# A change to a kernel

A Trainium2 kernel in raw Bass. Each change is traced through the code before it is run; then its result is given, and at the end why.

## The reference

~~~python
import numpy as np
import jax
import jax.numpy as jnp
def _softmax(x, axis=-1):
    return jax.nn.softmax(x, axis=axis)
def _gelu(x):
    return jax.nn.gelu(x, approximate=True)
def _silu(x):
    return jax.nn.silu(x)
def _sigmoid(x):
    return jax.nn.sigmoid(x)
def _layernorm(x, axis=-1, eps=1e-05):
    m = jnp.mean(x, axis=axis, keepdims=True)
    v = jnp.var(x, axis=axis, keepdims=True)
    return (x - m) / jnp.sqrt(v + eps)
def _scatter_add(tgt, idx, src, axis=0):
    return tgt.at[idx].add(src)
def _segment_sum(src, seg, n):
    return jax.ops.segment_sum(src, seg, n)
kernel_name = 'mk_adaln_d1_jaxref_r8_8dd2cb'
def setup_inputs(seed: int=0):
    np.random.seed(seed)
    _w = jnp.asarray
    def _L0_attn_setup():
        import jax, jax.numpy as jnp
        import numpy as np
        WINDOWP = 64
        LN_EPS = 1e-05
        def _layer_norm(y, g, b):
            mu = jnp.mean(y, axis=-1, keepdims=True)
            var = jnp.mean((y - mu) ** 2, axis=-1, keepdims=True)
            return (y - mu) * jax.lax.rsqrt(var + LN_EPS) * g + b
        key = jax.random.key(seed)
        ks = jax.random.split(key, 4)
        B, T, D = (8, 256, 128)
        feature = jax.random.normal(ks[0], (B, T, D), dtype=jnp.float32)
        wq_w = jax.random.normal(ks[1], (D, D), dtype=jnp.float32) * 0.02
        wq_b = jnp.zeros((D,), dtype=jnp.float32)
        w2_w = jax.random.normal(ks[2], (D,), dtype=jnp.float32) * 0.02
        w2_b = jnp.zeros((1,), dtype=jnp.float32)
        ln_g = jnp.ones((D,), dtype=jnp.float32)
        ln_b = jnp.zeros((D,), dtype=jnp.float32)
        return {'feature': feature, 'wq_w': wq_w, 'wq_b': wq_b, 'w2_w': w2_w, 'w2_b': w2_b, 'ln_g': ln_g, 'ln_b': ln_b}
    _L0_attn_in = _L0_attn_setup()
    def _L0_ffn_setup():
        import jax, jax.numpy as jnp
        import numpy as np
        D_MODEL = 128
        D_FF = 512
        NUM_EXPERTS = 8
        TOP_K = 2
        BATCH = 4
        SEQ = 256
        key = jax.random.key(seed)
        ks = jax.random.split(key, 8)
        s = 0.02
        x = jax.random.normal(ks[0], (BATCH, SEQ, D_MODEL), dtype=jnp.float32)
        router_w = jax.random.normal(ks[1], (D_MODEL, NUM_EXPERTS), dtype=jnp.float32) * s
        router_b = jnp.zeros((NUM_EXPERTS,), dtype=jnp.float32)
        W1 = jax.random.normal(ks[2], (NUM_EXPERTS, D_MODEL, D_FF), dtype=jnp.float32) * s
        b1 = jnp.zeros((NUM_EXPERTS, D_FF), dtype=jnp.float32)
        W2 = jax.random.normal(ks[3], (NUM_EXPERTS, D_FF, D_MODEL), dtype=jnp.float32) * s
        b2 = jnp.zeros((NUM_EXPERTS, D_MODEL), dtype=jnp.float32)
        return {'x': x, 'router_w': router_w, 'router_b': router_b, 'W1': W1, 'b1': b1, 'W2': W2, 'b2': b2}
    _L0_ffn_in = _L0_ffn_setup()
    _L0_c = _w((lambda *s: np.random.randn(*s).astype(np.float32) * 0.05)(32, 128))
    _L0_wmod = _w((lambda *s: np.random.randn(*s).astype(np.float32) * 0.05)(128, 6 * 128) * 128 ** (-0.5))
    _d = {'L0_attn_feature': _L0_attn_in['feature'], 'L0_attn_wq_w': _L0_attn_in['wq_w'], 'L0_attn_wq_b': _L0_attn_in['wq_b'], 'L0_attn_w2_w': _L0_attn_in['w2_w'], 'L0_attn_w2_b': _L0_attn_in['w2_b'], 'L0_attn_ln_g': _L0_attn_in['ln_g'], 'L0_attn_ln_b': _L0_attn_in['ln_b'], 'L0_ffn_router_w': _L0_ffn_in['router_w'], 'L0_ffn_router_b': _L0_ffn_in['router_b'], 'L0_ffn_W1': _L0_ffn_in['W1'], 'L0_ffn_b1': _L0_ffn_in['b1'], 'L0_ffn_W2': _L0_ffn_in['W2'], 'L0_ffn_b2': _L0_ffn_in['b2'], 'L0_c': _L0_c, 'L0_wmod': _L0_wmod}
    _x0 = _d['L0_attn_feature']
    _d['L0_attn_feature'] = jax.random.normal(jax.random.fold_in(jax.random.key(seed), 1), (32, 256, 128), dtype=_x0.dtype)
    del _x0
    return _d
def reference(L0_attn_feature, L0_attn_wq_w, L0_attn_wq_b, L0_attn_w2_w, L0_attn_w2_b, L0_attn_ln_g, L0_attn_ln_b, L0_ffn_router_w, L0_ffn_router_b, L0_ffn_W1, L0_ffn_b1, L0_ffn_W2, L0_ffn_b2, L0_c, L0_wmod):
    def _L0_attn_ref(feature, wq_w, wq_b, w2_w, w2_b, ln_g, ln_b):
        import jax, jax.numpy as jnp
        import numpy as np
        WINDOWP = 64
        LN_EPS = 1e-05
        def _layer_norm(y, g, b):
            mu = jnp.mean(y, axis=-1, keepdims=True)
            var = jnp.mean((y - mu) ** 2, axis=-1, keepdims=True)
            return (y - mu) * jax.lax.rsqrt(var + LN_EPS) * g + b
        B, T, D = feature.shape
        W = WINDOWP
        q_local = feature @ wq_w + wq_b
        init_buf = feature[:, :W, :]
        def step(buf, q_i):
            ki = jnp.concatenate([buf, jnp.zeros((B, 1, D), feature.dtype)], axis=1)
            scores = jnp.einsum('bwd,d->bw', q_i[:, None, :] * ki, w2_w) + w2_b[0]
            alpha = jax.nn.softmax(scores, axis=1)
            v_i = jnp.einsum('bwd,bw->bd', ki, alpha)
            new_buf = jnp.concatenate([buf[:, 1:, :], v_i[:, None, :]], axis=1)
            return (new_buf, v_i)
        qs = jnp.transpose(q_local[:, W:, :], (1, 0, 2))
        _, vs = jax.lax.scan(step, init_buf, qs)
        v_local = jnp.concatenate([feature[:, :W, :], jnp.transpose(vs, (1, 0, 2))], axis=1)
        y = jnp.tanh(v_local) * feature + feature
        return _layer_norm(y, ln_g, ln_b)
    def _L0_ffn_ref(x, router_w, router_b, W1, b1, W2, b2):
        import jax, jax.numpy as jnp
        import numpy as np
        D_MODEL = 128
        D_FF = 512
        NUM_EXPERTS = 8
        TOP_K = 2
        BATCH = 4
        SEQ = 256
        logits = jnp.einsum('bsd,de->bse', x, router_w) + router_b
        topk_scores, topk_idx = jax.lax.top_k(logits, TOP_K)
        topk_gates = jax.nn.softmax(topk_scores, axis=-1)
        onehot = jax.nn.one_hot(topk_idx, NUM_EXPERTS, dtype=x.dtype)
        combine = jnp.einsum('bsk,bske->bse', topk_gates, onehot)
        combine_e = jnp.moveaxis(combine, -1, 0)
        def expert_step(acc, params):
            w1, bb1, w2, bb2, c = params
            h = jax.nn.relu(jnp.einsum('bsd,df->bsf', x, w1) + bb1)
            y = jnp.einsum('bsf,fd->bsd', h, w2) + bb2
            return (acc + y * c[..., None], None)
        out, _ = jax.lax.scan(expert_step, jnp.zeros_like(x), (W1, b1, W2, b2, combine_e))
        return out
    x = L0_attn_feature
    mod = (_silu(L0_c) @ L0_wmod).reshape(L0_c.shape[0], 6, 1, -1)
    sa, ca, ga, sb, cb, gb = (mod[:, 0], mod[:, 1], mod[:, 2], mod[:, 3], mod[:, 4], mod[:, 5])
    ga = (2 * (ga >= 0) - 1) * jnp.maximum(jnp.abs(ga), 0.25)
    gb = (2 * (gb >= 0) - 1) * jnp.maximum(jnp.abs(gb), 0.25)
    h = _layernorm(x, axis=-1) * (1 + ca) + sa
    x = x + ga * _L0_attn_ref(h, L0_attn_wq_w, L0_attn_wq_b, L0_attn_w2_w, L0_attn_w2_b, L0_attn_ln_g, L0_attn_ln_b)
    h = _layernorm(x, axis=-1) * (1 + cb) + sb
    x = x + gb * _L0_ffn_ref(h, L0_ffn_router_w, L0_ffn_router_b, L0_ffn_W1, L0_ffn_b1, L0_ffn_W2, L0_ffn_b2)
    return x
_drawn_inputs = setup_inputs
def setup_inputs(seed=0):
    import zlib
    import numpy as np
    out = dict(_drawn_inputs(seed))
    spreads = {'L0_attn_wq_b': (0.0, 0.8),
     'L0_attn_ln_g': (1.0, 0.2),
     'L0_attn_ln_b': (0.0, 0.309),
     'L0_ffn_router_b': (0.0, 0.682),
     'L0_ffn_b1': (0.0, 0.8),
     'L0_ffn_b2': (0.0, 0.477)}
    factors = {'L0_attn_wq_w': 8.0,
     'L0_attn_w2_w': 8.0,
     'L0_ffn_router_w': 3.053,
     'L0_ffn_W1': 5.411,
     'L0_ffn_W2': 4.244}
    for name, (base, spread) in spreads.items():
        noise = np.random.default_rng([zlib.crc32(name.encode()), seed]).standard_normal(out[name].shape)
        drawn = base * np.exp(spread * noise) if base else spread * noise
        out[name] = jnp.asarray(drawn.astype(out[name].dtype))
    for name, factor in factors.items():
        out[name] = (out[name] * factor).astype(out[name].dtype)
    return out
~~~

## The kernel

This version passes the check below. Parts that the changes do not touch are left out, as marked.

~~~python
from contextlib import ExitStack
import concourse.bass as bass
from concourse import mybir
F32 = mybir.dt.float32
I32 = mybir.dt.int32
U32 = mybir.dt.uint32
ALU = mybir.AluOpType
ACT = mybir.ActivationFunctionType
AX = mybir.AxisListType
B, T, D = 32, 256, 128
W = 64
TB = 16
NBLK = T // TB
NSLOT = W // TB
G, GB = 4, B // 4
E, F = 8, 512
# ... lines 17 to 19 left out
NROWT = NBLK * G
NSCAN = NBLK - NSLOT
# ... lines 22 to 28 left out
CHUNKS = ((0, 6, 56), (6, 4, 42), (10, 3, 32), (13, 3, 32))
# ... lines 30 to 33 left out
MAXT = max(c[2] for c in CHUNKS)
# ... lines 35 to 44 left out
def _streams():
    tile, uses = 0, [0] * RING
    plan = [(("seg", n), c, k, s1 - s0) for n, (s0, s1, c, k, _) in enumerate(SEGMENTS) if k]
    plan += [(("tail", n), c, k, 1) for n, (c, k, _) in enumerate(TAIL)]
    for key, c, k, times in plan:
# ... lines 50 to 56 left out
    for key, c, k, times in plan:
# ... lines 58 to 69 left out
def adaln_block_kernel(nc, feature, wq_w, wq_b, w2_w, w2_b, ln_g, ln_b, router_w, router_b,
# ... lines 71 to 73 left out
    with ExitStack() as ctx:
# ... lines 75 to 84 left out
        x_sb = sb("x_sb", [128, NBLK, G, D])
        h_T = sb("h_T", [128, NBLK, TOK])
# ... lines 87 to 91 left out
        score = sb("score", [128, GB, W])
        coef = score[:, :, :].rearrange("p b k -> p (b k)").rearrange("p (l c) -> p l c", c=Q32)
        prob = score
# ... lines 95 to 104 left out
        mask = sb("mask", [128, NSLOT, W])
# ... lines 106 to 117 left out
        y_T = sb("y_T", [128, 512])
        z_sb = sb("z_sb", [128, G, D])
        h2_row = sb("h2_row", [128, G, D])
        h2_T = y_T
# ... lines 122 to 129 left out
        minus1 = sb("minus1", [128, G])
        mv_all = sb("mv_all", [128, NROWT, 2])
        rstd_all = sb("rstd_all", [128, NROWT])
        rt = sb("rt", [128, 6, G * E])
        logit, eq1, key1, logit2, eq2, key2 = (
            rt[:, k, :].rearrange("p (g e) -> p g e", e=E) for k in range(6))
        rv = sb("rv", [128, 7, G])
        top1, arg1, top2, arg2, dtop, etop, dsum = (rv[:, k, :] for k in range(7))
        rank_w = sb("rank_w", [128, E])
        hot1 = sb("hot1", [128, NROWT, E])
        hot2 = sb("hot2", [128, NROWT, E])
        g1_all = sb("g1_all", [128, NROWT])
        g2_all = sb("g2_all", [128, NROWT])
        lower = sb("lower", [128, 128])
        ones = sb("ones", [128, 128])
        iota_q = sb("iota_q", [128, 128])
        token1 = sb("token1", [128, 2, NROWT])
        spare = sb("spare", [128, MAXT])
        tile_lim = sb("tile_lim", [128, MAXR])
        keep = sb("keep", [128, E * MAXR])
        pick = sb("pick", [128, MAXR, E])
        tot_flat = prod[:, :, :].rearrange("p a b -> p (a b)")
        inc_flat = wgt[:, :, :].rearrange("p a b -> p (a b)")
        tiles_e = sb("tiles_e", [128, E])
        tiles_to = sb("tiles_to", [128, E])
        base_e = sb("base_e", [128, E])
        slot_f = sb("slot_f", [128, 2, MAXR])
        slot_i = sb("slot_i", [128, 2, MAXR], I32)
        part_i = sb("part_i", [128, 2, 2, MAXR], I32)
        lo_f = sb("lo_f", [128, 2, NROWT])
        hi_f = sb("hi_f", [128, 2, NROWT])
        o_flat = o_rows[:, :, :].rearrange("p b t -> p (b t)")
        v_flat = v_rows[:, :, :].rearrange("p b t -> p (b t)")
        oh_lo = [o_flat[:, 512 * h:512 * (h + 1)].rearrange("p (c r q) -> p c r q", c=2, r=2) for h in range(2)]
        oh_hi = [v_flat[:, 512 * h:512 * h + 4 * MAXT].rearrange("p (c r q) -> p c r q", c=2, r=2) for h in range(2)]
        tab = score[:, :, :].rearrange("p b k -> p (b k)")[:, 0:5 * MAXT].rearrange("p (n j) -> p n j", n=5)
        exp_f = sb("exp_f", [128, MAXT])
        pow8 = sb("pow8", [128, 8])
        word_f = sb("word_f", [128, 8])
        experts = sb("experts", [128, NWORDS], U32)
        take_row = sb("take_row", [128, NTILES], U32)
        give_row = sb("give_row", [128, NTILES], U32)
        xg = sb("xg", [128, RING, D])
        x_T = sb("x_T", [128, 2, 128])
        w1_cur = sb("w1_cur", [128, 3, F + FC])
        hid = sb("hid", [128, 2, FC, 128])
        y_out = sb("y_out", [128, RING, D])
        yc = sb("yc", [128, 2, 2, G, D])
        wq_sb = sb("wq_sb", [128, D])
        rw_sb = sb("rw_sb", [128, E])
        rb_sb = sb("rb_sb", [128, E])
        b2_sb = sb("b2_sb", [1, E, D])
        wqb_col = sb("wqb_col", [128, 1])
        wqb_w2 = sb("wqb_w2", [128, 1])
        w2_col = sb("w2_col", [128, 1])
        w2b_col = sb("w2b_col", [128, 1])
        mod_T = sb("mod_T", [128, 2, B])
        g_scale = sb("g_scale", [128, G, D])
        g_ffn = sb("g_ffn", [128, G, D])
        cb_row = sb("cb_row", [128, G, D])
        sb_row = sb("sb_row", [128, G, D])
        rows_in = [o_rows[:, :, :], v_rows[:, :, :], xg[:, :, :],
                   w1_cur[:, :, :].rearrange("p a f -> p (a f)")[:, 0:8 * D].rearrange("p (n d) -> p n d", d=D)]
        early = yc[:, :, :, :, :].rearrange("p a c g d -> p (a c g d)")
        wmod_sb = early[:, 0:6 * D]
        c_sb = early[0:B, 768:896]
        c_exp = early[0:B, 896:1024]
        c_den = early[0:B, 1024:1152]
        c_silu = early[0:B, 1152:1280]
        c_T = early[:, 1280:1280 + B]
        b1_rows = early[0:E * FC, 1312:1440]
# ... lines 201 to 206 left out
        ga_abs = y_T[:, :].rearrange("p (g q) -> p g q", g=G)
        ga_sgn = z_sb[:, :, :]
# ... lines 209 to 316 left out
        def _(sp):
# ... lines 318 to 343 left out
            def store_values(s):
                slot = s % NSLOT
# ... lines 346 to 378 left out
            for blk in range(NSLOT - 1):
                store_h2(blk)
            for s0, s1, _, _, comb in SEGMENTS:
                for s in range(s0, s1):
                    first = None if comb is None else CHUNKS[comb][0] + 2 * (s - s0)
                    if first is not None:
# ... lines 385 to 387 left out
                    store_h2(s + NSLOT - 1)
                    if first is not None:
# ... lines 390 to 392 left out
            store_h2(NBLK - 1)
            rest = range(TAIL[0][2][0], NBLK)
# ... lines 395 to 400 left out
            sp.wait_ge(s_ring, 16 * G * NSCAN + ROWS0)
            sp.wait_ge(s_h2st, 16 * NBLK + SEED)
            for b in range(2):
                sp.wait_ge(s_out[b], 16 * G * (NBLK // 2))
# ... lines 405 to 407 left out
        def _(pool):
# ... lines 409 to 437 left out
            for g in range(G):
# ... lines 439 to 443 left out
                for q in range(NSLOT):
# ... lines 445 to 452 left out
            for dst, count, step, base, per_row in (
# ... lines 454 to 456 left out
                    (spare[:, :], MAXT, 128, 1 + 2 * NTOK, 1),
# ... lines 458 to 462 left out
            for k in range(NFIRST):
# ... lines 464 to 473 left out
                for blk in range(3 * (k - 2), min(3 * (k - 1), NBLK)) if k >= 2 else ():
# ... lines 475 to 488 left out
            def gather(key, n):
# ... lines 490 to 492 left out
                if taken_by[q] is not None:
# ... lines 494 to 498 left out
            def scatter(key, n):
                _, k, _, tile0, _ = STREAMS[key]
                q = n % k % RING
                pool.wait_ge(s_yo, tile0 + n + 1 + SEED2)
# ... lines 503 to 510 left out
            def body(blk, key, it):
                k, times = STREAMS[key][1:3] if key else (0, 0)
                for t in range(TICKS if blk is not None else k + DONE + 1):
                    if blk is not None and t == 1:
                        rstd_of(2 * blk + 1)
                    if blk is not None and t == EPI_NORM - 1:
                        rstd_of(2 * blk + 2)
                    if t < k and it * k + t + LEAD < k * times:
                        gather(key, it * k + t + LEAD)
                    if 0 <= t - DONE < k:
                        scatter(key, it * k + t - DONE)
            for blk in range(NSLOT - 1):
                body(blk, None, 0)
            for n, (s0, s1, chunk, _, _) in enumerate(SEGMENTS):
                key = ("seg", n) if chunk is not None else None
                if key:
                    begin(key)
                for s in range(s0, s1):
                    body(s + NSLOT - 1, key, s - s0)
            body(NBLK - 1, None, 0)
            for n in range(len(TAIL)):
                begin(("tail", n))
                body(None, ("tail", n), 0)
        @block.scalar
        def _(act):
# ... lines 536 to 553 left out
            def tanh_values(blk, slot, done):
                wait_apart(act, s_yT, blk + SEED)
                wait_apart(act, s_vT, done)
                act.activation(gate_T[:, :].rearrange("p (b t) -> p b t", t=TB),
                               ring_T[:, :, bass.ds(slot * TB, TB)], ACT.Tanh).then_inc(s_tanh, 1)
            def scale_attn(blk):
                act.wait_ge(s_rs, 2 * blk + 1)
                for g in range(G):
                    m = act.activation(z_sb[:, g, :], ps_epi[:, D * g:D * (g + 1)], ACT.Identity,
                                       scale=rstd[:, g:g + 1], bias=nmr[:, g:g + 1])
                m.then_inc(s_z, 1)
            def normalise(blk, g):
                if g == 0:
                    wait_apart(act, s_rs, 2 * blk + 2)
                act.activation(z_sb[:, g, :], x_sb[:, blk, g, :], ACT.Identity,
                               scale=rstd[:, g:g + 1], bias=nmr[:, g:g + 1]).then_inc(s_xn, 1)
            def h2_cols(blk):
                act.wait_ge(s_h2ps, blk + 1)
                act.activation(h2_T[:, :], ps_epi[:, :], ACT.Copy).then_inc(s_h2, 1)
# ... lines 573 to 579 left out
            def window_exp(s):
                act.wait_ge(s_cen, s + 1)
                act.activation(prob[:, :, :], score[:, :, :], ACT.Exp).then_inc(s_p, 1)
            def zero_exp(s):
                act.activation(z_zero, m_old, ACT.Exp, scale=-1.0, bias=w2b_col[:, 0:1]).then_inc(s_ez, 1)
            def old_rows(s):
                act.wait_ge(s_o_ps, s + 1 + SEED)
                act.activation(o_rows[:, :, :], ps_wide[:, :].rearrange("p (b d) -> p b d", d=D),
                               ACT.Copy).then_inc(s_o, 1)
            def values_out(s, half):
                act.wait_ge(s_v_ps, 2 * s + 1 + half)
                if half == 0:
                    act.wait_ge(s_ring, 16 * G * s + ROWS0)
                act.activation(v_rows[:, 4 * half:4 * half + 4, :],
                               ps_wide[:, 512 * half:512 * (half + 1)].rearrange("p (b d) -> p b d", d=D),
                               ACT.Copy).then_inc(s_v, 1)
            def step_exp(s, j):
                act.wait_ge(s_max, s * TB + j + 1)
                act.activation(wgt[:, j, 0:j + 1], cross[:, 0:j + 1, j], ACT.Exp,
                               bias=neg_max[:, j:j + 1]).then_inc(s_e, 1)
            def tile_cols(n, i):
                act.wait_ge(s_xTp, n + i + 1)
                act.wait_ge(s_h1, n + i + 1)
                act.activation(x_T[:, i % 2, :], ps_x[:, 0:128], ACT.Copy).then_inc(s_xT, 1)
            def relu(n, i, f):
                if f == 0:
                    act.wait_ge(s_h1, n + i + 1 + SEED2)
                    act.wait_ge(s_y, n + i + 1)
                m = act.activation(hid[:, i % 2, f, :], ps_h[:, i % 2, 128 * f:128 * (f + 1)], ACT.Relu,
                                   bias=w1_cur[:, i % 3, F + f:F + f + 1])
                if f == FC - 1:
                    m.then_inc(s_hid, 1)
            def tile_out(n, i, used):
                act.wait_ge(s_y, n + i + 1 + SEED2)
                act.wait_ge(s_give[i % RING], 16 * used + 16)
                act.activation(y_out[:, i % RING, :], ps_y[:, 0:128], ACT.Copy).then_inc(s_yo, 1)
# ... lines 616 to 627 stand in the diff
                    if 0 <= i < k:
                        tile_out(n, i, STREAMS[key][4][i % RING] + it * ring_uses(k, i % RING) + i // RING)
                    if scan:
                        if t == STEP0 + 2:
                            old_rows(s)
                        if t == NEXT_Q:
                            queries_out(s + 1)
# ... lines 635 to 640 stand in the diff
                            normalise(blk, t - EPI_NORM)
# ... lines 642 to 647 stand in the diff
                        tile_cols(n, t - OUT)
                    if 0 <= t - RELU < k:
# ... lines 650 to 663 stand in the diff
        @block.tensor
        def _(pe):
            pe.wait_ge(s_ident, 1)
            pe.wait_ge(s_pro, PRO_SILU)
            pe.wait_ge(s_cond, 48)
            pe.transpose(ps_epi[:, B:B + E * FC], b1_rows, ident[0:E * FC, 0:E * FC])
            pe.transpose(ps_epi[:, 0:B], c_silu, ident[0:B, 0:B]).then_inc(s_ct, 1)
            pe.wait_ge(s_pro, PRO_CT)
            for n, k in enumerate((0, 1)):
                m = pe.matmul(ps_scan[:, B * n:B * (n + 1)], wmod_sb[:, D * k:D * (k + 1)], c_T,
                              start=True, stop=True)
            m.then_inc(s_mod, 1)
            pe.wait_ge(s_ctrep, 1)
            for dst, k in ((ps_wide[:, 0:512], 2), (ps_wide[:, 512:1024], 5), (ps_h[:, 0, :], 4), (ps_h[:, 1, :], 3)):
                for g in range(G):
                    m = pe.matmul(dst[:, D * g:D * (g + 1)], c_rep[:, g, :],
                                  wmod_sb[:, D * k:D * (k + 1)], start=True, stop=True)
            m.then_inc(s_gprod, 1)
            def transpose_groups(dst, src, sem_done):
                for g in range(G):
                    m = pe.transpose(dst[:, 128 * g:128 * (g + 1)], src[:, 128 * g:128 * (g + 1)], ident[:, :])
                m.then_inc(sem_done, 1)
            pe.wait_ge(s_moded, 1)
            for n in range(NFIRST):
                pe.wait_ge(s_xn1, n + 1)
                if n >= 2:
                    pe.wait_ge(s_h, n - 1)
                for i in range(8):
                    m = pe.transpose(norm_banks(n)[i // 4][:, 128 * (i % 4):128 * (i % 4 + 1)],
                                     rows_in[n % 4][:, i, :], ident[:, :])
                m.then_inc(s_xt1, 1)
            pe.wait_ge(s_const, 1)
            for half in range(2):
                if half:
                    pe.wait_ge(s_ring, 1)
                else:
                    pe.wait_ge(s_vT, SEED2)
# ... lines 701 to 706 left out
            def y_to_rows(blk):
                pe.wait_ge(s_yT, blk + 1 + SEED)
                transpose_groups(ps_epi, y_T, s_ytok)
# ... lines 710 to 714 left out
            def logits(blk):
                pe.wait_ge(s_h2, blk + 1)
                for g in range(G):
                    m = pe.matmul(ps_epi[:, E * g:E * (g + 1)], h2_T[:, 128 * g:128 * (g + 1)], rw_sb[:, :],
                                  start=True, stop=True)
                m.then_inc(s_lg, 1)
            def queries(s):
                pe.wait_ge(s_r, s * N_R + SEED)
                pe.matmul(ps_scan[:, :], wq_sb[:, :], h_T[:, (s + NSLOT) % NBLK, :], start=True,
                          stop=True).then_inc(s_q_ps, 1)
            def scores(s):
                pe.wait_ge(s_q, s + 1)
                wait_apart(pe, s_vT, 2 * s + SEED2)
# ... lines 728 to 764 left out
            def route(n):
                blk0, nb, nt = CHUNKS[n]
# ... lines 767 to 771 left out
                for m in range(2 * t0, 2 * (t0 + nr)):
                    q, c, r = m // 4, m // 2 % 2, m % 2
                    pe.wait_ge(s_oh, q + 1)
                    pe.matmul(ps_epi[:, 0:nt], oh_lo[q % 2][:, c, r, :], oh_hi[q % 2][:, c, r, 0:nt],
# ... lines 776 to 789 left out
            def tile_output(n, i, e):
                pe.wait_ge(s_hid, n + i + 1 + SEED2)
                pe.wait_ge(s_yo, n + i + SEED2)
# ... lines 793 to 799 left out
            def body(s, blk, scan, key, it, n):
                k = STREAMS[key][1] if key else 0
                m = packed(k)
                words = [pe.value_load(experts[0:1, bass.ds(it * (k // m) + WORD0[key] + w, 1)], min_val=0,
                                       max_val=8 ** m - 1) for w in range(k // m)] if k else []
                for t in range(TICKS if blk is not None else k + DONE + 1):
                    if scan:
                        if t == 1:
                            cross_scores(s)
                            weigh_old(s)
                        if t == NEXT_Q:
                            queries(s + 1)
                        if t == STEP0 + TB:
                            values_cols(s)
                            scores(s + 1)
                            for half in range(2):
                                values_rows(s, half)
                    if blk is not None:
                        if t == 0:
                            y_to_rows(blk)
                        if t == EPI_COLS:
                            h2_to_cols(blk)
                        if t == EPI_LOGITS:
                            logits(blk)
                    i = t - HIDDEN
                    if 0 <= i < k:
                        tile_hidden(n, i)
                    i = t - OUTPUT
                    if 0 <= i < k:
                        tile_output(n, i, words[i // m] // 8 ** (i % m) % 8)
                    if t < k:
                        tile_transpose(n, t, STREAMS[key][4][t % RING] + it * ring_uses(k, t % RING) + t // RING)
            queries(0)
            scores(0)
            with pe.Fori(0, NSLOT - 1) as blk:
                body(None, blk, False, None, 0, 0)
            for n, (s0, s1, chunk, k, _) in enumerate(SEGMENTS):
                key = ("seg", n) if chunk is not None else None
                with pe.Fori(s0, s1) as s:
                    tile = s * k + (STREAMS[key][3] - s0 * k) if key else 0
                    body(s, s + NSLOT - 1, True, key, s - s0, tile)
                if n < len(CHUNKS) - 1:
                    route(n)
            body(None, NBLK - 1, False, None, 0, 0)
            route(len(CHUNKS) - 1)
            for n in range(len(TAIL)):
                key = ("tail", n)
                body(None, None, False, key, 0, STREAMS[key][3])
        @block.vector
        def _(dve):
# ... lines 850 to 856 left out
            for free in (s_h1, s_hid, s_y, s_yo):
                dve.sem_inc(free, SEED2)
# ... lines 859 to 879 left out
            st_all = score[:, :, :].rearrange("p a b -> p (a b)")[:, 0:NROWT * 6].rearrange("p (n k) -> p n k", k=6)
# ... lines 881 to 922 left out
            for q in range(NSLOT):
# ... lines 924 to 932 left out
            def gate_h(blk):
                dve.wait_ge(s_tanh, blk + 1)
                dve.scalar_tensor_tensor(y_T[:, :], gate_T[:, :], 1.0, h_T[:, blk, :], ALU.add,
                                         ALU.mult).then_inc(s_yT, 1)
# ... lines 937 to 947 left out
            def epilogue(p, blk):
# ... lines 949 to 951 left out
                if P_SCALE <= p < P_SCALE + 8:
                    if g == 0:
                        dve.wait_ge(s_z, blk + 1)
                    dve.tensor_tensor(z_sb[:, g, :], z_sb[:, g, :], g_scale[:, g, :], ALU.mult).then_inc(s_zg, 1)
                if P_RES <= p < P_RES + 8:
                    dve.wait_ge(s_zg, G * blk + g + 1)
                    dve.tensor_tensor(x_sb[:, blk, g, :], z_sb[:, g, :], x_sb[:, blk, g, :], ALU.add).then_inc(s_x1, 1)
# ... lines 959 to 967 left out
                if P_MOD <= p < P_MOD + 8:
                    dve.wait_ge(s_xn, G * blk + g + 1)
                    dve.tensor_tensor(z_sb[:, g, :], z_sb[:, g, :], cb_row[:, g, :], ALU.mult).then_inc(s_h2a, 1)
                if P_SHIFT <= p < P_SHIFT + 8:
# ... lines 972 to 974 left out
                    m = dve.tensor_tensor(h2_row[:, g, :], z_sb[:, g, :], sb_row[:, g, :], ALU.add)
# ... lines 976 to 981 left out
            def route_a(blk):
# ... lines 983 to 991 left out
                for lg, eq, key, hot, top, arg in ((logit, eq1, key1, hots[0], top1, arg1),
                                                   (logit2, eq2, key2, hots[1], top2, arg2)):
                    if lg is logit2:
# ... lines 995 to 1017 left out
            def route(n):
                blk0, nb, nt = CHUNKS[n]
                t0, nr = G * blk0, G * nb
                rows, tiles = slice(t0, t0 + nr), slice(TILE0[n], TILE0[n] + nt)
# ... lines 1022 to 1034 left out
                step(dve.tensor_tensor_scan(inc_flat[:, 0:E * nr], keep[:, 0:E * nr], tot_flat[:, 0:E * nr], 0.0,
                                            ALU.mult, ALU.add))
                count = pick[:, 0:nr, :].rearrange("p r e -> p (r e)").rearrange("p (e k) -> p e k", e=E)
                step(dve.tensor_tensor(count, inc[:, :, nr - 1:nr].to_broadcast([128, E, nr]),
                                       tile_lim[:, 0:nr].unsqueeze(1).to_broadcast([128, E, nr]), ALU.is_gt))
                step(dve.tensor_reduce(tiles_e[:, :], count, AX.X, ALU.add))
                step(dve.tensor_tensor_scan(tiles_to[:, :], ones[:, 0:E], tiles_e[:, :], 0.0, ALU.mult, ALU.add))
                step(dve.tensor_tensor(base_e[:, :], tiles_to[:, :], tiles_e[:, :], ALU.subtract))
                step(dve.tensor_tensor(inc, inc, tot, ALU.subtract))
                step(dve.scalar_tensor_tensor(inc, base_e[:, :].unsqueeze(2).to_broadcast([128, E, nr]),
                                              128.0, inc, ALU.mult, ALU.add))
                step(dve.tensor_tensor(pick[:, 0:nr, :], rank, inc.rearrange("p e r -> p r e"), ALU.add))
                for k, hot in enumerate((hot1, hot2)):
                    step(dve.tensor_tensor(scratch[k], pick[:, 0:nr, :], hot[:, rows, :], ALU.mult))
                    step(dve.tensor_reduce(slot_f[:, k, 0:nr], scratch[k], AX.X, ALU.add))
                step(dve.tensor_copy(slot_i[:, :, 0:nr], slot_f[:, :, 0:nr]))
                step(dve.tensor_scalar(part_i[:, 0, :, 0:nr], slot_i[:, :, 0:nr], 127, None, ALU.bitwise_and))
                step(dve.tensor_scalar(part_i[:, 1, :, 0:nr], slot_i[:, :, 0:nr], 7, None, ALU.arith_shift_right))
                step(dve.tensor_copy(lo_f[:, :, rows], part_i[:, 0, :, 0:nr]))
                step(dve.tensor_copy(hi_f[:, :, rows], part_i[:, 1, :, 0:nr]))
                dve.wait_ge(s_ring, 16 * G * SEGMENTS[n][1] + ROWS0)
                for q in range(t0 // 2, (t0 + nr) // 2):
                    two, h = slice(2 * q, 2 * q + 2), q % 2
                    if q >= 2:
                        dve.wait_ge(s_tab, 4 * (q - 1))
                    dve.tensor_tensor(oh_lo[h], iota_q[:, :].unsqueeze(1).unsqueeze(1).to_broadcast([128, 2, 2, 128]),
                                      lo_f[:, :, two].unsqueeze(3).to_broadcast([128, 2, 2, 128]), ALU.is_equal)
                    dve.tensor_tensor(oh_hi[h][:, :, :, 0:nt],
                                      iota_q[:, 0:nt].unsqueeze(1).unsqueeze(1).to_broadcast([128, 2, 2, nt]),
                                      hi_f[:, :, two].unsqueeze(3).to_broadcast([128, 2, 2, nt]),
                                      ALU.is_equal).then_inc(s_hi, 1)
                    dve.wait_ge(s_hi, q + 1)
# ... lines 1067 to 1073 stand in the diff
                word0, m, words = PACK[n]
                in_words = exp_f[:, 0:nt].rearrange("p (w i) -> p w i", i=m)
                step(dve.tensor_tensor(in_words, in_words, pow8[:, 0:m].unsqueeze(1).to_broadcast([128, words, m]),
                                       ALU.mult))
                step(dve.tensor_reduce(word_f[:, 0:words], in_words, AX.X, ALU.add))
                step(dve.tensor_copy(experts[:, word0:word0 + words], word_f[:, 0:words]))
                dve.wait_ge(s_tab, 2 * (t0 + nr))
                number, less, second, empty, away = (tab[:, k, 0:nt] for k in range(5))
                step(dve.tensor_copy(number, ps_epi[:, 0:nt]))
                step(dve.tensor_scalar(less, number, -1.0, 0.0, ALU.add, ALU.max))
                step(dve.tensor_scalar(second, number, float(NTOK), -float(NTOK), ALU.is_gt, ALU.mult))
                step(dve.tensor_tensor(take_row[:, tiles], less, second, ALU.add))
                step(dve.tensor_scalar(empty, number, 0.0, 128.0 * TILE0[n], ALU.is_equal, ALU.mult))
                step(dve.tensor_tensor(less, number, empty, ALU.add))
                step(dve.tensor_scalar(second, number, 0.0, None, ALU.is_equal))
                step(dve.tensor_tensor(away, second, spare[:, 0:nt], ALU.mult))
                dve.tensor_tensor(give_row[:, tiles], away, less, ALU.add).then_inc(s_tabs, 1)
                dve.wait_ge(s_tabs, n + 1)
            def tile_weights(n, i, e):
                wait_apart(dve, s_hid, n + (i if i >= 3 else SEED2))
                dve.tensor_copy(w1_cur[:, i % 3, :], w1_sb[:, e, :]).then_inc(s_w1c, 1)
            def combine(i, blk, b, half):
                g = i % G
                y1, y2 = yc[:, b, 0, g, :], yc[:, b, 1, g, :]
                if i == 0:
                    dve.wait_ge(s_yc[b], 32 * half + 32)
                if i >= G:
                    dve.wait_ge(s_cmb, 15 * blk + i - G + 1)
                if i < G:
                    dve.tensor_scalar(y1, y1, g1_all[:, bass.ds(blk * G + g, 1)], None, ALU.mult).then_inc(s_cmb, 1)
                elif i < 2 * G:
                    dve.scalar_tensor_tensor(y1, y2, g2_all[:, bass.ds(blk * G + g, 1)], y1, ALU.mult,
# ... lines 1106 to 1111 left out
            def window_max(s):
                dve.wait_ge(s_s_ps, s + 1)
                dve.scalar_tensor_tensor(score[:, :, :], ps_scan[:, :].rearrange("p (b k) -> p b k", k=W),
                                         w2b_col[:, 0:1],
                                         mask[:, s % NSLOT, :].unsqueeze(1).to_broadcast([128, GB, W]),
                                         ALU.add, ALU.add).then_inc(s_sm, 1)
                dve.wait_ge(s_sm, s * N_SM + 1)
                dve.tensor_reduce(m_score, score[:, :, :], AX.X, ALU.max).then_inc(s_sm, 1)
                dve.wait_ge(s_sm, s * N_SM + 2)
                dve.tensor_scalar(m_old, m_score, w2b_col[:, 0:1], None, ALU.max).then_inc(s_sm, 1)
                dve.wait_ge(s_sm, s * N_SM + 3)
                dve.tensor_tensor(score[:, :, :], score[:, :, :], m_old.unsqueeze(2).to_broadcast([128, GB, W]),
                                  ALU.subtract).then_inc(s_cen, 1)
                dve.transpose(s_T[:, :, :, :].rearrange("p b k i -> p (b k) i"),
                              ps_scan[:, :].rearrange("p (n c) -> p n c", c=Q32)).then_inc(s_sT, 1)
# ... lines 1127 to 1166 left out
                dve.wait_ge(s_prod, s * TB + j + 1)
                dve.tensor_reduce(z_new, prod[:, TB, 0:j + 1], AX.X, ALU.add).then_inc(s_zsum, 1)
                dve.tensor_reduce(col[:, :], prod[:, :, 0:j + 1], AX.X, ALU.add).then_inc(s_sum, 1)
                dve.wait_ge(s_zsum, s * TB + j + 1)
                dve.reciprocal(z_inv, z_new).then_inc(s_zinv, 1)
                place(4 * j + 2)
                dve.wait_ge(s_zinv, s * TB + j + 1)
                dve.tensor_scalar(cross[:, j, 0:TB + 1], col[:, :], z_inv, None, ALU.mult).then_inc(s_col, 1)
                place(4 * j + 3)
            def step_row(s, j):
                dve.scalar_tensor_tensor(cross[:, 0:j + 1, j], wgt[:, j, 0:j + 1], z_inv,
                                         unit[:, TB - 1 - j:TB], ALU.mult, ALU.mult).then_inc(s_row, 1)
            def coefficients(s):
                dve.wait_ge(s_row, s * TB + TB)
                dve.transpose(coef[:, :, :], cross[:, 0:TB, :]).then_inc(s_coef_T, 1)
                dve.wait_ge(s_coef_T, s + 1)
                for half in range(2):
                    some = slice(4 * half, 4 * half + 4)
                    dve.tensor_tensor(coef_bd[:, some, :, 0:TB].rearrange("p b g l -> p g b l"),
                                      coef[:, :, some].rearrange("p l b -> p b l").unsqueeze(1).to_broadcast(
                                          [128, G, 4, TB]),
                                      own_g[:, :].unsqueeze(2).unsqueeze(3).to_broadcast([128, G, 4, TB]),
                                      ALU.mult).then_inc(s_coef, 1)
            def values_cols(s, half):
                wait_apart(dve, s_vT_ps, 2 * s + 1 + half)
                some = slice(4 * half, 4 * half + 4)
                dve.tensor_copy(ring_T[:, :, bass.ds((s % NSLOT) * TB, TB)].rearrange(
                                    "p (g b) t -> p g b t", g=G)[:, :, some, :],
                                ps_wide[:, 512 * half:512 * half + 4 * G * TB].rearrange(
                                    "p (b g t) -> p g b t", g=G, t=TB)
                                ).then_inc(s_vT, 1)
            dve.wait_ge(s_router, 16 * 3)
# ... lines 1199 to 1205 stand in the diff
                                        max_val=8 ** m - 1) for w in range(k // m)] if k else []
                def place(p):
                    if blk is not None and p < 4 * TB:
                        epilogue(p, blk)
                    if p % 2 and p // 32 < len(comb):
# ... lines 1211 to 1220 stand in the diff
                        stats_attn(blk)
                    if scan and t == 1:
                        build_system(s)
                    if scan and 0 <= j < TB:
                        step_max(s, j)
                        if j:
                            step_row(s, j - 1)
                        if 0 <= t - OUT < k:
                            i = t - OUT
                            tile_weights(n, i, words[i // m] // 8 ** (i % m) % 8)
                        place(4 * j)
                        step_mix(s, j, place)
                    elif j >= 0 and not scan:
                        for p in range(4):
                            place(4 * j + p)
                    if scan and j == TB:
                        dve.wait_ge(s_col, s * TB + TB)
                        step_row(s, TB - 1)
                        coefficients(s)
                    if blk is not None and j == TB:
                        route_a(blk)
                    if scan and j == TB:
                        values_cols(s, 0)
# ... lines 1244 to 1252 stand in the diff
                key = ("seg", n) if chunk is not None else None
                with dve.Fori(s0, s1) as s:
                    tile = s * k + (STREAMS[key][3] - s0 * k) if key else 0
                    pair = ()
                    if comb is not None:
                        first = CHUNKS[comb][0]
                        assert first % 2 == 0
                        pair = [(s * 2 + (first - 2 * s0 + b), b, s + (first // 2 - s0)) for b in range(2)]
# ... lines 1261 to 1267 stand in the diff
                body(None, None, False, key, 0, STREAMS[key][3], [(blk, blk % 2, blk // 2) for blk in blocks])
            for blk in range(CHUNKS[-1][0], NBLK):
                for i in range(4 * G):
                    combine(i, blk, blk % 2, blk // 2)
SEED = 1
SEED2 = 2
ROWS0 = 2
PRO_SILU, PRO_CT, PRO_GATES = 3, 4, 19
RT_DTOP, N_RT = 13, 16
N_SM, N_R = 7, 3
EPI_NORM = STEP0 + 8
EPI_COLS = STEP0 + 14
EPI_LOGITS = STEP0 + 15
P_SCALE, P_RES, P_STATS, P_AGGR, P_MOD, P_SHIFT = 0, 8, 16, 24, 40, 48
_INS = ['L0_attn_feature', 'L0_attn_wq_w', 'L0_attn_wq_b', 'L0_attn_w2_w', 'L0_attn_w2_b', 'L0_attn_ln_g',
        'L0_attn_ln_b', 'L0_ffn_router_w', 'L0_ffn_router_b', 'L0_ffn_W1', 'L0_ffn_b1', 'L0_ffn_W2',
        'L0_ffn_b2', 'L0_c', 'L0_wmod']
_OUTS = [((32, 256, 128), 'float32')]
def kernel(**inputs):
    import numpy as _np
    import concourse.bacc as _bacc
    from concourse import mybir as _mybir
    from concourse.bass_utils import run_bass_kernel_spmd as _run
    nc = _bacc.Bacc("TRN2", target_bir_lowering=False, num_devices=1)
    arrays, args = {}, []
    for name in _INS:
        a = _np.ascontiguousarray(inputs[name])
        arrays[f"in_{name}_dram"] = a
        args.append(nc.dram_tensor(f"in_{name}_dram", a.shape, _mybir.dt.from_np(a.dtype), kind="ExternalInput").ap())
    for i, (shape, dtype) in enumerate(_OUTS):
        dt = _mybir.dt.from_np(_np.dtype(dtype))
# ... lines 1299 to 1303 left out
~~~

## The check

Each version is built for the chip and then run in the instruction-level simulator with its race detector on. The run must end, and the outputs must be finite and agree with the reference within bounds. A version can fail by a data race, a semaphore race, a deadlock, NaN or inf, wrong values, a read of memory that it has not written, or a refusal by the build. The simulator fills memory that was never written with NaN and refuses most reads of bytes that still belong to an earlier tile.

## Change 1, to the kernel above

~~~diff
--- before.py
+++ after.py
@@ -616,12 +616,7 @@
             def body(s, blk, done, scan, key, it, n):
                 k = STREAMS[key][1] if key else 0
                 for t in range(TICKS if blk is not None else k + DONE + 1):
-                    if blk is not None and t == 0:
-                        tanh_values(blk, blk % NSLOT, done)
                     if scan:
-                        if t == 0:
-                            window_exp(s)
-                            zero_exp(s)
                         if STEP0 <= t < STEP0 + TB:
                             step_exp(s, t - STEP0)
                     i = t - DONE
@@ -635,6 +630,8 @@
                     if blk is not None:
                         if t == STEP0 + TB:
                             top_exp(blk)
+                            if done is not None:
+                                tanh_values(blk + 1, (blk + 1) % NSLOT, done)
                         if t == 1:
                             scale_attn(blk)
                         if EPI_NORM <= t < EPI_NORM + G:
@@ -642,6 +639,8 @@
                         if t == EPI_LOGITS:
                             h2_cols(blk)
                     if scan and t == STEP0 + TB:
+                        window_exp(s + 1)
+                        zero_exp(s + 1)
                         for half in range(2):
                             values_out(s, half)
                     if 0 <= t - OUT < k:
@@ -650,14 +649,17 @@
                         for f in range(FC):
                             relu(n, t - RELU, f)
             queries_out(0)
+            tanh_values(0, 0, SEED2)
+            window_exp(0)
+            zero_exp(0)
             with act.Fori(0, NSLOT - 1) as blk:
                 body(None, blk, SEED2, False, None, 0, 0)
             for n, (s0, s1, chunk, k, _) in enumerate(SEGMENTS):
                 key = ("seg", n) if chunk is not None else None
                 with act.Fori(s0, s1) as s:
                     tile = s * k + (STREAMS[key][3] - s0 * k) if key else 0
-                    body(s, s + NSLOT - 1, 2 * s + SEED2, True, key, s - s0, tile)
-            body(None, NBLK - 1, 2 * NSCAN + SEED2, False, None, 0, 0)
+                    body(s, s + NSLOT - 1, 2 * s + 2 + SEED2, True, key, s - s0, tile)
+            body(None, NBLK - 1, None, False, None, 0, 0)
             for n in range(len(TAIL)):
                 key = ("tail", n)
                 body(None, None, None, False, key, 0, STREAMS[key][3])
@@ -1067,7 +1069,7 @@
                     dve.tensor_tensor(oh_hi[h][:, :, :, 0:nt], oh_hi[h][:, :, :, 0:nt],
                                       token1[:, :, two].unsqueeze(3).to_broadcast([128, 2, 2, nt]),
                                       ALU.mult).then_inc(s_oh, 1)
-                ends = y_T[:, 0:nt * (E - 1)].rearrange("p (j e) -> p j e", e=E - 1)
+                ends = h2_T[:, 0:nt * (E - 1)].rearrange("p (j e) -> p j e", e=E - 1)
                 step(dve.tensor_tensor(ends, iota_q[:, 0:nt].unsqueeze(2).to_broadcast([128, nt, E - 1]),
                                        tiles_to[:, 0:E - 1].unsqueeze(1).to_broadcast([128, nt, E - 1]), ALU.is_ge))
                 step(dve.tensor_reduce(exp_f[:, 0:nt], ends, AX.X, ALU.add))
@@ -1199,7 +1201,7 @@
             dve.wait_ge(s_w1, 16)
             dve.wait_ge(s_const, 1)
             dve.wait_ge(s_shift, 1)
-            def body(s, blk, scan, key, it, n, comb):
+            def body(s, blk, scan, key, it, n, comb, more=True):
                 k = STREAMS[key][1] if key else 0
                 m = packed(k)
                 words = [dve.value_load(experts[0:1, bass.ds(it * (k // m) + WORD0[key] + w, 1)], min_val=0,
@@ -1211,10 +1213,6 @@
                         combine(p % 32 // 2, *comb[p // 32])
                 for t in range(TICKS if blk is not None else k + DONE):
                     j = t - STEP0
-                    if scan and t == 0:
-                        window_max(s)
-                    if blk is not None and t == 0:
-                        gate_h(blk)
                     if scan and t == 1:
                         window_sum(s)
                     if blk is not None and t == 1:
@@ -1244,9 +1242,15 @@
                         values_cols(s, 1)
                     if blk is not None and j == TB:
                         route_b(blk)
+                        if more:
+                            gate_h(blk + 1)
+                    if scan and j == TB:
+                        window_max(s + 1)
                     i = t - OUT
                     if 0 <= i < k and not (scan and 0 <= j < TB):
                         tile_weights(n, i, words[i // m] // 8 ** (i % m) % 8)
+            gate_h(0)
+            window_max(0)
             with dve.Fori(0, NSLOT - 1) as blk:
                 body(None, blk, False, None, 0, 0, ())
             for n, (s0, s1, chunk, k, comb) in enumerate(SEGMENTS):
@@ -1261,7 +1265,7 @@
                     body(s, s + NSLOT - 1, True, key, s - s0, tile, pair)
                 if n < len(CHUNKS) - 1:
                     route(n)
-            body(None, NBLK - 1, False, None, 0, 0, ())
+            body(None, NBLK - 1, False, None, 0, 0, (), more=False)
             route(len(CHUNKS) - 1)
             for n, (_, _, blocks) in enumerate(TAIL):
                 key = ("tail", n)
~~~

### Trace

1. Hunks in order.
- Act body: `tanh_values` at t == 0 and `window_exp(s)`, `zero_exp(s)` go (gate_T, score/prob, z_zero; s_tanh, s_p, s_ez).
- Act t == STEP0 + TB: `tanh_values(blk + 1, ...)` and `window_exp(s + 1)`, `zero_exp(s + 1)` come in, before `values_out`.
- Act prologue calls are added for index 0; `done` becomes `2 * s + 2 + SEED2`, and None for the last block.
- DVE route: `ends` is renamed from `y_T` to `h2_T`.
- DVE body: new `more`; `window_max(s)` and `gate_h(blk)` leave t == 0.
- DVE j == TB: `gate_h(blk + 1)` after `route_b`, `window_max(s + 1)` after that; index 0 calls stand before the loop; the last body takes `more=False`.

2. Indices of tanh. NSLOT = 4, NBLK = 16, NSCAN = 12. The first loop has blk 0, 1, 2 and prepares 1, 2, 3 from slots 1, 2, 3 with SEED2. Scan trip s = 0 has blk 3 and prepares 4 from slot 0, with done = 4. `values_cols(0, 0)` and `values_cols(0, 1)` write slot `(s % NSLOT) * TB` = 0 and raise s_vT from 2 to 4. Middle trip s = 5: blk 8, prepares 9, slot 1, done 14; s = 5 writes slot 1. Last trip s = 11: prepares 15, slot 3, done 26. Then blk 15 has None and `more=False`, so Act and DVE each process 16 blocks. The counts agree.

3. Is gate_T overwritten while in use? `wait_apart(act, s_yT, blk + SEED)` for blk + 1 asks for blk + 1 + 1, which `gate_h(0)` to `gate_h(blk)` supply. The previous gate read is over. That wait closes it.

4. Is there a cycle at t == STEP0 + TB? On Act, tanh waits for s_vT 2s+4, and `window_exp(s + 1)` for s_cen s+2, both ahead of `values_out(s)`. On DVE, `values_cols` depends on PE `values_cols(s)`; `gate_h(blk + 1)` on tanh; `window_max(s + 1)` on s_s_ps s+2. PE issues `values_cols(s)`, `scores(s + 1)`, then `values_rows`. `scores(s + 1)` needs s_q s+2, from Act at NEXT_Q, and s_vT 2s+4. None of these printed waits needs `values_out(s)`. At s = 11 `window_max(12)` needs s_s_ps 13; `queries(s + 1)` and `scores(s + 1)` are unconditional and `queries(0)`, `scores(0)` stand in front, so 13 arrives. No cycle in the printed lines.

5. Does `gate_h(blk + 1)` overwrite y_T while it is h2_T? `h2_T = y_T`: Act `h2_cols(blk)` writes it at EPI_LOGITS = STEP0 + 15, and PE `logits(blk)` reads it and raises s_lg. DVE reaches `gate_h(blk + 1)` after `route_a(blk)` and `route_b(blk)`, which work on those logits; their waits are left out, but routing must have the logits of this block. Within a loop trip the alias is probably safe.

6. What happens between segments? DVE runs `route(n)` after segment n's Fori for n < 3. At that time y_T already holds `gate_h(s1 + 3)`, the first block of the next segment, not yet transposed. The route then executes `ends = h2_T[:, 0:nt * (E - 1)]` and writes it with `ALU.is_ge`. The rename moves nothing, because `h2_T = y_T` is untouched. With nt = 56 the write covers columns 0 to 391 of 512; with 42, 0 to 293; with 32, 0 to 223. No later `gate_h` for that block runs: the next body's gate is for blk + 1.

7. Does PE read y_T before that write instead? PE issues its own `route(n)` first, with `pe.wait_ge(s_oh, q + 1)`, then the next body: `pe.value_load(experts...)`, then at t == 0 `y_to_rows(blk)` with `pe.wait_ge(s_yT, blk + 1 + SEED)`. That s_yT value has been there since the previous body, so it no longer orders PE after the DVE route. However `experts` is written by DVE from `exp_f`, reduced from `ends`, and PE loads it ahead of `y_to_rows`. The order for that load must come from a wait on s_tabs or similar in left-out lines (776 to 789). If it waits on s_tabs, which is raised by the route's last instruction, both the `ends` write and the `number` read of ps_epi precede `y_to_rows`. Then there is no race: PE deterministically transposes 0/1 comparisons.

8. Size of that damage. `ends` depends on the column and not on the partition, so each affected token's row is constant over D. Layer norm of a constant row gives ln_b instead of the normalised row, finite thanks to eps if the usual form is used. In the block after route(0), 392 of 512 token columns are wrong at order-one size, then 294 and 224 in the next two. The residual and the FFN input follow it.

9. Same question for score. `window_max(s1)` writes score, and Act `window_exp(s1)` turns it into prob in place, both at the end of the last trip of segment n. `tab` is `score[...][:, 0:5*MAXT]`, 280 of 512 columns. `route(n)` writes `number`, `less`, `second`, `empty`, `away` there. The following body's `window_sum(s1)` at t == 1 takes prob, which now has table numbers in it. No new `window_max(s1)` comes. So the window weights of s = s1 are wrong as well.

10. Is the tab write a race with Act `window_exp(s1)`? DVE passes `dve.wait_ge(s_ring, 16 * G * SEGMENTS[n][1] + ROWS0)` before the one-hots and tab. Those stores carry `values_out(s1 - 1)`, issued on Act after `window_exp(s1)`. The Trainium skill's PSUM page calls the ScalarE queue strict FIFO, so that store's data implies the exponent instruction is finished. Ordered, assuming the stores wait for s_v in left-out lines. The result is overwritten, not raced.

11. Remaining: `coef` is also score; `coefficients(s)` consumes it on DVE before `window_max(s + 1)`. m_old and z_zero of step s are used before s_cen s+2 lets `zero_exp(s + 1)` run. Operands keep their engines and memories. NaN would need an infinite weight or a zero sum; tab values are finite numbers, so that is unlikely.

12. Weighing: two certain clobbers, of y_T by `ends` and of score by `tab`, both on every schedule. The data race on y_T or ps_epi between PE and DVE is possible only if the left-out PE wait does not cover the route's end. The forecast is finite wrong values, with a data race as second choice.

Verdict before the run: it gives wrong values (chance of passing: 3 in 100).

### Result

The version gave wrong values.

~~~text
output 0 (32, 256, 128): relative error 1.002e-01 (under 2e-2 is asked for); farthest at (2, 174, 66): 0.10658001899719238 for -1.9721496105194092
~~~

## Trying a fix

Steps 6 and 9 found it: `ends` overwrites the early `gate_h` result in `y_T`, and `tab` overwrites the early window in `score`. The message's relative error 1.002e-01 is that finite damage. Both route scratch areas need memory holding nothing between segments; `z_sb` does.

~~~diff
--- before.py
+++ after.py
@@ -163,5 +163,5 @@
         oh_lo = [o_flat[:, 512 * h:512 * (h + 1)].rearrange("p (c r q) -> p c r q", c=2, r=2) for h in range(2)]
         oh_hi = [v_flat[:, 512 * h:512 * h + 4 * MAXT].rearrange("p (c r q) -> p c r q", c=2, r=2) for h in range(2)]
-        tab = score[:, :, :].rearrange("p b k -> p (b k)")[:, 0:5 * MAXT].rearrange("p (n j) -> p n j", n=5)
+        tab = z_sb[:, :, :].rearrange("p g d -> p (g d)")[:, 0:5 * MAXT].rearrange("p (n j) -> p n j", n=5)
         exp_f = sb("exp_f", [128, MAXT])
         pow8 = sb("pow8", [128, 8])
@@ -1070,5 +1070,6 @@
                                       token1[:, :, two].unsqueeze(3).to_broadcast([128, 2, 2, nt]),
                                       ALU.mult).then_inc(s_oh, 1)
-                ends = h2_T[:, 0:nt * (E - 1)].rearrange("p (j e) -> p j e", e=E - 1)
+                ends = z_sb[:, :, :].rearrange("p g d -> p (g d)")[:, 0:nt * (E - 1)].rearrange(
+                    "p (j e) -> p j e", e=E - 1)
                 step(dve.tensor_tensor(ends, iota_q[:, 0:nt].unsqueeze(2).to_broadcast([128, nt, E - 1]),
                                        tiles_to[:, 0:E - 1].unsqueeze(1).to_broadcast([128, nt, E - 1]), ALU.is_ge))
~~~

`z_sb` holds 512 columns; `ends` takes 392, and `tab` reuses 280 after `ends` is reduced. The old block's last printed `z_sb` reads precede the route on the DVE, and Act's next `scale_attn` waits for `s_rs`, likely fed by the following `stats_attn`. No space is added. The risk is a left-out alias, such as `scratch` or `rank` over `s_T`, which `window_max` now also fills early. Chance of passing: 82 in 100.

The patched version passed the check.

The pass confirms that the two moves together end the wrong values with no race reported; neither was run alone, and the patched version was not run on a chip. It cures the fault, and the early `gate_h` and `window_max` stay. It gives up `z_sb` as free space during a route. Issuing `gate_h` and `window_max` after `route(n)` at segment ends would not do alone. On Act, `values_out(s1 - 1)` stands behind `window_exp(s1)`, which waits for `window_max(s1)`, while `route(n)` waits on `s_ring` for the stores of those values. If the stores wait for `s_v` in left-out lines, that is a deadlock, unless `window_exp` and `zero_exp` are moved behind `values_out` there as well (not run). The `s_rs` feed remains a guess at left-out lines.

## Why change 1 failed

The deciding rule, from the code, is that scratch must not be written on a value's bytes between the write of that value and its last read. Before the change, `gate_h` and `window_max` stood at t == 0 of the next body, after `route(n)` in DVE program order, and rewrote both buffers in full. A chip would be harmed too, because each overwrite follows the early `gate_h` and `window_max` in DVE program order and, with the waits of steps 7 and 10 (`s_tabs` on PE, `s_ring` on DVE), falls between the early value and the next body's read of it (not run).

The trace in hindsight. The forecast of the trace was right, and by the right cause. Steps 6 and 9 decided it. The column counts recount as 56·7 = 392, 42·7 = 294 and 32·7 = 224, and 5·56 = 280 is the width of the `tab` view; routes with smaller nt write 5·42 = 210 and 5·32 = 160 columns of it. The patched version has neither clobber, since both `ends` and `tab` moved.

Steps 5, 7, 9 and 10 rest in part on left-out lines: the waits of `route_a` and `route_b`, PE's wait before reading `experts`, the body of `window_sum`, and the store's wait on s_v. Step 8's layer norm form is the usual one in the reference, but the kernel's lines that make `rstd` and `nmr` are left out. The first result reports wrong values and no race, which fits steps 7 and 10; it does not separate the shares of the two clobbers.

To carry over. When a producer is moved ahead of a block that runs between two loops, list every scratch view in that block and resolve its aliases down to the base buffer, since a buffer that was dead there may now hold the next iteration's input.
